# Causal mask of the first score pass moved from the tensor engine to the vector engine's maximum, with the SBUF layout rearranged to make room

A Trainium2 kernel in raw Bass, reviewed for correctness before it was run.

## The reference

~~~python
import numpy as np
import jax
import jax.numpy as jnp
def _softmax(x, axis=-1):
    return jax.nn.softmax(x, axis=axis)
def _gelu(x):
    return jax.nn.gelu(x, approximate=True)
def _silu(x):
    return jax.nn.silu(x)
def _sigmoid(x):
    return jax.nn.sigmoid(x)
def _layernorm(x, axis=-1, eps=1e-05):
    m = jnp.mean(x, axis=axis, keepdims=True)
    v = jnp.var(x, axis=axis, keepdims=True)
    return (x - m) / jnp.sqrt(v + eps)
def _scatter_add(tgt, idx, src, axis=0):
    return tgt.at[idx].add(src)
def _segment_sum(src, seg, n):
    return jax.ops.segment_sum(src, seg, n)
kernel_name = 'mk_seq_postln_d1_jaxref_r8_7b13cb'
def setup_inputs(seed: int=0):
    np.random.seed(seed)
    _w = jnp.asarray
    def _L0_attn_setup():
        import jax, jax.numpy as jnp
        import numpy as np
        B, S, HID = (1, 256, 512)
        NH, NKV = (32, 8)
        HD = HID // NH
        GROUPS = NH // NKV
        ROPE_THETA = 10000.0
        def _rope_cos_sin(seq_len, head_dim, dtype=jnp.float32):
            inv_freq = 1.0 / ROPE_THETA ** (jnp.arange(0, head_dim, 2, dtype=jnp.float32) / head_dim)
            t = jnp.arange(seq_len, dtype=jnp.float32)
            freqs = jnp.outer(t, inv_freq)
            emb = jnp.concatenate([freqs, freqs], axis=-1)
            return (jnp.cos(emb).astype(dtype), jnp.sin(emb).astype(dtype))
        def _rotate_half(x):
            x1, x2 = jnp.split(x, 2, axis=-1)
            return jnp.concatenate([-x2, x1], axis=-1)
        def _apply_rope(x, cos, sin):
            return x * cos[None, None] + _rotate_half(x) * sin[None, None]
        key = jax.random.key(seed)
        k1, k2, k3, k4, k5 = jax.random.split(key, 5)
        return {'hidden_states': jax.random.normal(k1, (B, S, HID), jnp.float32), 'Wq': jax.random.normal(k2, (NH * HD, HID), jnp.float32) * 0.02, 'Wk': jax.random.normal(k3, (NKV * HD, HID), jnp.float32) * 0.02, 'Wv': jax.random.normal(k4, (NKV * HD, HID), jnp.float32) * 0.02, 'Wo': jax.random.normal(k5, (HID, NH * HD), jnp.float32) * 0.02}
    _L0_attn_in = _L0_attn_setup()
    def _L0_ffn_setup():
        import jax, jax.numpy as jnp
        import numpy as np
        HID, INTER = (512, 1792)
        B, S = (2, 256)
        def _binary_diff_weight(w, base):
            d = w - base
            coeff = jnp.mean(jnp.abs(d))
            return base + coeff * jnp.sign(d)
        key = jax.random.key(seed)
        ks = jax.random.split(key, 7)
        return {'hidden_states': jax.random.normal(ks[0], (B, S, HID), dtype=jnp.float32), 'w1': jax.random.normal(ks[1], (INTER, HID), dtype=jnp.float32) * 0.02, 'mean_w1': jax.random.normal(ks[2], (INTER, HID), dtype=jnp.float32) * 0.02, 'w2': jax.random.normal(ks[3], (HID, INTER), dtype=jnp.float32) * 0.02, 'mean_w2': jax.random.normal(ks[4], (HID, INTER), dtype=jnp.float32) * 0.02, 'w3': jax.random.normal(ks[5], (INTER, HID), dtype=jnp.float32) * 0.02, 'mean_w3': jax.random.normal(ks[6], (INTER, HID), dtype=jnp.float32) * 0.02}
    _L0_ffn_in = _L0_ffn_setup()
    _d = {'L0_attn_hidden_states': _L0_attn_in['hidden_states'], 'L0_attn_Wq': _L0_attn_in['Wq'], 'L0_attn_Wk': _L0_attn_in['Wk'], 'L0_attn_Wv': _L0_attn_in['Wv'], 'L0_attn_Wo': _L0_attn_in['Wo'], 'L0_ffn_w1': _L0_ffn_in['w1'], 'L0_ffn_mean_w1': _L0_ffn_in['mean_w1'], 'L0_ffn_w2': _L0_ffn_in['w2'], 'L0_ffn_mean_w2': _L0_ffn_in['mean_w2'], 'L0_ffn_w3': _L0_ffn_in['w3'], 'L0_ffn_mean_w3': _L0_ffn_in['mean_w3']}
    _x0 = _d['L0_attn_hidden_states']
    _d['L0_attn_hidden_states'] = jax.random.normal(jax.random.fold_in(jax.random.key(seed), 1), (4, 512, 512), dtype=_x0.dtype)
    del _x0
    return _d
def reference(L0_attn_hidden_states, L0_attn_Wq, L0_attn_Wk, L0_attn_Wv, L0_attn_Wo, L0_ffn_w1, L0_ffn_mean_w1, L0_ffn_w2, L0_ffn_mean_w2, L0_ffn_w3, L0_ffn_mean_w3):
    def _L0_attn_ref(hidden_states, Wq, Wk, Wv, Wo):
        import jax, jax.numpy as jnp
        import numpy as np
        B, S, HID = (1, 256, 512)
        NH, NKV = (32, 8)
        HD = HID // NH
        GROUPS = NH // NKV
        ROPE_THETA = 10000.0
        def _rope_cos_sin(seq_len, head_dim, dtype=jnp.float32):
            inv_freq = 1.0 / ROPE_THETA ** (jnp.arange(0, head_dim, 2, dtype=jnp.float32) / head_dim)
            t = jnp.arange(seq_len, dtype=jnp.float32)
            freqs = jnp.outer(t, inv_freq)
            emb = jnp.concatenate([freqs, freqs], axis=-1)
            return (jnp.cos(emb).astype(dtype), jnp.sin(emb).astype(dtype))
        def _rotate_half(x):
            x1, x2 = jnp.split(x, 2, axis=-1)
            return jnp.concatenate([-x2, x1], axis=-1)
        def _apply_rope(x, cos, sin):
            return x * cos[None, None] + _rotate_half(x) * sin[None, None]
        bsz, q_len, _ = hidden_states.shape
        q = (hidden_states @ Wq.T).reshape(bsz, q_len, NH, HD).transpose(0, 2, 1, 3)
        k = (hidden_states @ Wk.T).reshape(bsz, q_len, NKV, HD).transpose(0, 2, 1, 3)
        v = (hidden_states @ Wv.T).reshape(bsz, q_len, NKV, HD).transpose(0, 2, 1, 3)
        cos, sin = _rope_cos_sin(q_len, HD, hidden_states.dtype)
        q = _apply_rope(q, cos, sin)
        k = _apply_rope(k, cos, sin)
        k = jnp.repeat(k, GROUPS, axis=1)
        v = jnp.repeat(v, GROUPS, axis=1)
        scale = 1.0 / jnp.sqrt(jnp.asarray(HD, hidden_states.dtype))
        logits = jnp.einsum('bhqd,bhkd->bhqk', q, k) * scale
        causal = jnp.tril(jnp.ones((q_len, q_len), dtype=bool))
        logits = jnp.where(causal[None, None], logits, jnp.finfo(logits.dtype).min)
        attn = jax.nn.softmax(logits, axis=-1)
        out = jnp.einsum('bhqk,bhkd->bhqd', attn, v)
        out = out.transpose(0, 2, 1, 3).reshape(bsz, q_len, NH * HD)
        return out @ Wo.T
    def _L0_ffn_ref(hidden_states, w1, mean_w1, w2, mean_w2, w3, mean_w3):
        import jax, jax.numpy as jnp
        import numpy as np
        HID, INTER = (512, 1792)
        B, S = (2, 256)
        def _binary_diff_weight(w, base):
            d = w - base
            coeff = jnp.mean(jnp.abs(d))
            return base + coeff * jnp.sign(d)
        W1 = _binary_diff_weight(w1, mean_w1)
        W2 = _binary_diff_weight(w2, mean_w2)
        W3 = _binary_diff_weight(w3, mean_w3)
        gate = jnp.einsum('bsh,ih->bsi', hidden_states, W1)
        up = jnp.einsum('bsh,ih->bsi', hidden_states, W3)
        h = jax.nn.silu(gate) * up
        return jnp.einsum('bsi,hi->bsh', h, W2)
    x = L0_attn_hidden_states
    x = _layernorm(x + _L0_attn_ref(x, L0_attn_Wq, L0_attn_Wk, L0_attn_Wv, L0_attn_Wo), axis=-1)
    x = _layernorm(x + _L0_ffn_ref(x, L0_ffn_w1, L0_ffn_mean_w1, L0_ffn_w2, L0_ffn_mean_w2, L0_ffn_w3, L0_ffn_mean_w3), axis=-1)
    return x
_drawn_inputs = setup_inputs
def setup_inputs(seed=0):
    import zlib
    import numpy as np
    out = dict(_drawn_inputs(seed))
    spreads = {}
    factors = {'L0_attn_Wq': 8.0, 'L0_attn_Wk': 8.0}
    for name, (base, spread) in spreads.items():
        noise = np.random.default_rng([zlib.crc32(name.encode()), seed]).standard_normal(out[name].shape)
        drawn = base * np.exp(spread * noise) if base else spread * noise
        out[name] = jnp.asarray(drawn.astype(out[name].dtype))
    for name, factor in factors.items():
        out[name] = (out[name] * factor).astype(out[name].dtype)
    return out
~~~

## The kernel before

This version passed the check below.

Parts that the change does not touch are left out, as marked.

~~~python
from contextlib import ExitStack
import numpy as np
import concourse.bass as bass
from concourse import mybir
F32 = mybir.dt.float32
F32R = mybir.dt.float32r
BF16 = mybir.dt.bfloat16
ALU = mybir.AluOpType
ACT = mybir.ActivationFunctionType
AX_X = mybir.AxisListType.X
P = 128
B, S, D = 4, 512, 512
NH, NKV, HD = 32, 8, 16
GH = NH // NKV
F = 1792
KT = D // P
QT = S // P
NT = F // P
SCALE = float(HD) ** -0.5
EPS = 1e-5
MASKED = -3.0e38
ROWS = 6 * HD
Q_PARTS = (0, 0, 1, 1, 0, 2)
K_PARTS = (0, 1, 0, 1, 2, 0)
U1 = [(0, 0, 4), (1, 0, 2), (1, 2, 2)] + [(t, h, 1) for t in (2, 3) for h in range(GH)]
U2 = [(t, h, 1) for t in (0, 1) for h in range(GH)] + [(2, 0, 2), (2, 2, 2), (3, 0, 4)]
NU = len(U1)
LAST2 = [max(n for n, u in enumerate(U2) if u[0] == t) for t in range(QT)]
LAG = 2
NCO = NT
V_TILE, K_TILE = 5, 4
PROJECT = {0: (V_TILE, "cur"), 1: (2, "cur"), 2: (3, "cur"), 4: (0, "nxt"), 5: (K_TILE, "nxt"), 6: (1, "nxt")}
PROJECT_AT = (3, 5, 7, 8)
TURN = {1: 0, 3: 1}
ROPES = {1: 3, 2: 4, 4: 5, 5: 6, 6: 7}
SPLIT_X = {(2, 10): (0, 1), (3, 9): (2,), (3, 10): (3,)}
FIRST = ((K_TILE, 0), (0, 1), (1, 2))
N_ROPE = 5
OUT_STEP = 4
# ... lines 40 to 92 left out
def layer(nc, xt, x, wqkv, wo, wall, cos, sin, ident, identf, mask, out):
    with ExitStack() as top:
        def sem(name):
            return top.enter_context(nc.semaphore(name))
# ... lines 97 to 162 left out
        PS = top.enter_context(nc.psum_tensor("PS", [P, 8, 512], F32))
        y = top.enter_context(nc.sbuf_tensor("y", [P, B * QT, D], F32))
        idf = top.enter_context(nc.sbuf_tensor("idf", [P, P], F32))
        asum = top.enter_context(nc.sbuf_tensor("asum", [P, 3, NCO], F32))
        csum = top.enter_context(nc.sbuf_tensor("csum", [P, 4], F32))
        coef = top.enter_context(nc.sbuf_tensor("coef", [P, 4], F32))
        onesf = top.enter_context(nc.sbuf_tensor("onesf", [P, P], F32))
        bnst = top.enter_context(nc.sbuf_tensor("bnst", [P, QT, 6], F32))
        mv = top.enter_context(nc.sbuf_tensor("mv", [P, QT, 2], F32))
        sd = top.enter_context(nc.sbuf_tensor("sd", [P, QT], F32))
        mean = top.enter_context(nc.sbuf_tensor("mean", [P, QT], F32))
        shift = top.enter_context(nc.sbuf_tensor("shift", [P, QT], F32))
        rs = top.enter_context(nc.sbuf_tensor("rs", [P, QT], F32))
        BANK_Y = 4
        PAIRS = NT // 2
        UNITS = 2 * B
        def turn_bank(n):
            return n % 2 + (2 if n >= (B - 1) * KT else 0)
        o_dram = nc.dram_tensor("o_dram", (KT, 2 * GH, 2 * HD, S), F32, kind="Internal").ap()
        inv_dram = nc.dram_tensor("inv_dram", (KT, 2 * GH, S), F32, kind="Internal").ap()
        k_dram = nc.dram_tensor("k_dram", (3, HD, NKV, S), BF16, kind="Internal").ap()
        with ExitStack() as ctx:
            def sb(name, shape, dt):
                return ctx.enter_context(nc.sbuf_tensor(name, shape, dt))
            NC = NH * HD + 2 * NKV * HD
            NM = 3 * GH * QT
            woH, woL = sb("woH", [P, KT, D], F32R), sb("woL", [P, KT, D], F32R)
            idb, mk = sb("idb", [P, P], BF16), sb("mk", [P, P], BF16)
            Oe = sb("Oe", [P, S], F32)
            Oc = sb("Oc", [P, KT, S], F32)
            den, inv = sb("den", [P, 2 * GH * S // P], F32), sb("inv", [P, 2 * GH * S // P], F32)
            Inv = sb("Inv", [P, S], F32)
            OH, OL = sb("OH", [P, KT, S], F32R), sb("OL", [P, KT, S], F32R)
            negM = sb("negM", [P, 2, GH, QT], F32)
            negR = sb("negR", [P, GH, QT], F32)
            mp_all = sb("mp", [P, P], BF16)
            mp = mp_all[:, 0:NM].rearrange("p (a h t) -> p a h t", a=3, h=GH)
            mT = sb("mT", [NM, P], BF16)
            with ExitStack() as first:
                def sb1(name, shape, dt):
                    return first.enter_context(nc.sbuf_tensor(name, shape, dt))
                wqH, wqL = sb1("wqH", [P, KT, NC], F32R), sb1("wqL", [P, KT, NC], F32R)
                xH, xL = sb1("xH", [P, KT, S], F32R), sb1("xL", [P, KT, S], F32R)
                xraw = sb1("xraw", [P, 2, S], F32)
                cs, sn = sb1("cs", [P, S], F32), sb1("sn", [P, S], F32)
                vT = sb1("vT", [P, S], F32)
                rp = sb1("rp", [P, 2, S], F32)
                co = sb1("co", [P, 2, 2, 512], F32)
                parts = sb1("parts", [P, 3, S], BF16)
                Qs, Ks = sb1("Qs", [P, NH, S], BF16), sb1("Ks", [P, NKV, S], BF16)
                Pt = sb1("Pt", [P, 2, GH, S], F32)
                V = sb1("V", [P, QT, NKV, 2 * HD], F32)
            XH, XL = sb("XH", [P, KT, B, S], F32R), sb("XL", [P, KT, B, S], F32R)
            Wr, WH, WL = [], [], []
            for i in range(2):
                Wr.append(sb(f"Wr{i}", [P, 3, 2, 512], F32))
                WH.append(sb(f"WH{i}", [P, 3, 512], F32R))
                WL.append(sb(f"WL{i}", [P, 3, 512], F32R))
            sg = sb("sg", [P, 2, S], F32)
            hH, hL = sb("hH", [P, 2, S], F32R), sb("hL", [P, 2, S], F32R)
            hb, hf = sb("hb", [P, S], F32), sb("hf", [P, S], F32)
            raw = Qs[:].rearrange("p h s -> p (h s)").bitcast(F32)
            Q0 = NH * S // 2 - KT * (NC + D)
            raw_q = raw[:, Q0:Q0 + KT * NC].rearrange("p (k n) -> p k n", k=KT)
            raw_o = raw[:, Q0 + KT * NC:].rearrange("p (k n) -> p k n", k=KT)
            def g_bank(parity):
                return PS[:, BANK_G + parity, :]
            def sections(run):
                run.section(Section(0, False, True, True))
                for b in range(1, B - 1):
                    run.section(Section(b, True, True, True))
                run.section(Section(B - 1, True, True, False))
                run.section(Section(B, True, False, False))
            with nc.Block() as block:
                @block.sync
                def _(sp):
                    for k in range(KT):
                        if k < 2:
                            sp.dma_start(xraw[:, k], xt[0, :, k, :]).then_inc(xt_in[k], 16)
                        sp.dma_start(raw_q[:, k], wqkv[:, k]).then_inc(wq_in[k], 16)
                    for k in range(2, KT):
                        sp.wait_ge(xsplit, k - 1)
                        sp.dma_start(xraw[:, k % 2, :], xt[0, :, k, :]).then_inc(xt_in[k % 2], 16)
                    for dst, src in ((cs[:], cos), (sn[:], sin), (idb[:], ident), (mk[:], mask), (idf[:], identf),
                                     (raw_o, wo)):
                        sp.dma_start(dst, src).then_inc(raw_in, 16)
                    def load(i, par):
                        for t in range(3):
                            sp.dma_start(Wr[par][:, t], wall[t, i]).then_inc(w_in[par], 16)
                    def load_xt(b, k):
                        hold(sp, xsplit, b * KT + k - 1, passed)
                        sp.dma_start(xraw[:, k % 2, :], xt[b, :, k, :]).then_inc(xt_in[k % 2], 16)
                    def load_co(b, c):
                        hold(sp, co_abs, b * NCO + c + 1, passed)
                        sp.dma_start(co[:, c % 2], wall[b, c]).then_inc(co_in[c % 2], 16)
                    def stack_q(i, r, part, done):
                        hold(sp, done, r + 1, passed)
                        for n in range(6):
                            if Q_PARTS[n] == part:
                                sp.dma_start(Qs[HD * n:HD * (n + 1), 8 * i:8 * i + 8, :],
                                             parts[:, part, :]).then_inc(q_in[i], 16)
                    def keep_k(r, part, done):
                        hold(sp, done, r + 1, passed)
                        sp.dma_start(k_dram[part], parts[:, part, :]).then_inc(k_kept, 16)
                    def stack_k(b, half):
                        hold(sp, k_kept, b * 48, passed)
                        h = slice(4 * half, 4 * half + 4)
                        for n in range(6):
                            sp.dma_start(Ks[HD * n:HD * (n + 1), h, :], k_dram[K_PARTS[n], :, h, :]).then_inc(k_in[half], 16)
                    def stacks(tile, b, r, part):
                        done = (hi_out, mid_out, lo_out)[part]
                        if tile == K_TILE and isinstance(r, int) and r == 0:
                            sp.wait_ge(done, 1)
                            for n in range(6):
                                if K_PARTS[n] == part:
                                    sp.dma_start(Ks[HD * n:HD * (n + 1), :, :], parts[:, part, :]).then_inc(k_in[0], 16)
                        elif tile == K_TILE:
                            keep_k(r, part, done)
# ... lines 281 to 284 left out
                    def section(sec):
                        b = sec.b
                        for st in range(NKV):
                            if not sec.cur and st == 0:
                                sp.wait_ge(p2_done, (B * NKV - 2) * NU)
                                load(0, 0)
                            if sec.nxt and st < NCO // 2:
# ... lines 292 to 315 left out
                            if m:
                                hold(sp, g_free, m[0] + 3, passed)
                                h = GH * sec.behind(st, 1)[1]
                                sp.dma_start(Qs[ROWS:ROWS + 3, h:h + GH, :], mT[:]).then_inc(max_in, 16)
                            t = sec.tile(st, 4)
                            if t:
# ... lines 322 to 330 left out
                            t = sec.tile(st, 3)
# ... lines 332 to 342 left out
                            t = sec.tile(st, 4)
                            if t:
                                hold(sp, o_norm, t[0] + 1, passed)
                                hold(sp, inv_kept, t[0] * 16 + 16, passed)
                                sp.dma_start(Inv[:], inv_dram[t[1]].unsqueeze(1).broadcast_to([2 * GH, HD, S])
                                             ).then_inc(inv_in, 16)
                            if not sec.cur and st == 4:
# ... lines 350 to 364 left out
                            sp.dma_start(out[B - 1, :, t, :], y[:, (B - 1) * QT + t, :]).then_inc(stored, 16)
                    sp.wait_ge(stored, (B - 1 + QT) * 16)
                @block.gpsimd
                def _(pool):
                    def weight_diff(it, par):
                        pool.wait_ge(w_in[par], (it + 1) * 48)
                        for t in range(3):
                            w = Wr[par][:, t]
                            pool.tensor_tensor(w[:, 0], w[:, 0], w[:, 1], ALU.subtract).then_inc(w_diff, 1)
                    def split_max(g):
                        m = negM[:, g[1] % 2]
                        hold(pool, max_in, g[0] * 16 + 16, passed)
                        hold(pool, p1_free, g[0] * NU + NU + 3, passed)
                        pool.tensor_copy(mp[:, 0], m).then_inc(max_part, 1)
                        pool.wait_ge(max_part, g[0] * 3 + 1)
                        pool.tensor_tensor(negR[:], m, mp[:, 0], ALU.subtract).then_inc(max_part, 1)
                        hold(pool, max_part, g[0] * 3 + 2, passed)
                        pool.tensor_copy(mp[:, 1], negR[:]).then_inc(max_part, 1)
                        pool.wait_ge(max_part, g[0] * 3 + 3)
                        pool.tensor_tensor(mp[:, 2], negR[:], mp[:, 1], ALU.subtract).then_inc(max_split, 1)
                    def rope_add(r, n):
                        pool.wait_ge(g_free, n + 3)
                        pool.tensor_tensor(rp[:, 0], rp[:, 0], rp[:, 1], ALU.add).then_inc(added, 1)
                    def remainder(r):
                        pool.wait_ge(hi_out, r + 1)
                        pool.tensor_tensor(rp[:, 1], rp[:, 0], parts[:, 0], ALU.subtract).then_inc(rest, 1)
                    def low(r):
                        pool.wait_ge(mid_out, r + 1)
                        pool.tensor_tensor(parts[:, 2], rp[:, 1], parts[:, 1], ALU.subtract).then_inc(lo_out, 1)
                    def split_x(b, k):
                        pool.wait_ge(xhigh, b * KT + k + 1)
                        pool.tensor_tensor(xL[:, k], xraw[:, k % 2], xH[:, k].bitcast(F32), ALU.subtract
                                           ).then_inc(xsplit, 1)
                    def diff(b, c):
                        pool.wait_ge(co_in[c % 2], (b * (NCO // 2) + c // 2 + 1) * 16)
                        pool.tensor_tensor(co[:, c % 2, 0], co[:, c % 2, 0], co[:, c % 2, 1],
                                           ALU.subtract).then_inc(co_diff, 1)
                    def section(sec):
                        b = sec.b
                        for st in range(NKV):
# ... lines 405 to 415 left out
                            t = sec.tile(st, 5)
# ... lines 417 to 426 left out
                            if t:
                                pool.wait_ge(o_high, t[0] + 1)
                                pool.tensor_tensor(OL[:, t[1]], Oc[:, t[1]], OH[:, t[1]].bitcast(F32), ALU.subtract
                                                   ).then_inc(o_split, 1)
                            if sec.nxt and st in (2, 3):
# ... lines 432 to 448 left out
                def _(act):
# ... lines 450 to 452 left out
                    def sigmoid(n, par):
                        act.wait_ge(gu_done, n * 2 + 1)
                        act.wait_ge(h_out, n + 1)
                        act.activation(sg[:, par], PS[:, 2 * par, :], ACT.Sigmoid).then_inc(sig_out, 1)
                    def std(b):
                        act.wait_ge(var2_out, b + 1)
                        act.activation(rs[:], sd[:], ACT.Sqrt).then_inc(std2_out, 1)
                        act.wait_ge(shift2_out, b + 1)
                        for t in range(QT if b < B - 1 else 2):
                            yt = y[:, b * QT + t, :]
                            act.activation(yt, yt, ACT.Identity, bias=shift[:, t:t + 1], scale=rs[:, t:t + 1]
                                           ).then_inc(normed, 1)
                    def pair(it, first, last):
                        for u in range(UNITS):
                            i, b = u // B, u % B
# ... lines 468 to 477 left out
                    def turned_high(n):
                        act.wait_ge(t_done, n + 1)
                        act.activation(XH[:, n % KT, n // KT, :], PS[:, turn_bank(n), :], ACT.Copy).then_inc(t_high, 1)
                    def begin_ffn():
                        sigmoid(0, 0)
# ... lines 483 to 489 left out
                    def exp_unit(g, n):
                        t, h, m = U2[n]
                        w = S - P * t
                        act.wait_ge(p2_done, g[0] * NU + n + 1)
                        if h == 0:
                            act.wait_ge(pv_done, g[0] * QT + t + 1)
# ... lines 496 to 498 left out
                    def o_copy(g):
                        act.wait_ge(pv_done, g[0] * QT + QT + 2)
                        act.wait_ge(o_kept, g[0] * 16 + 16)
                        act.activation(Oe[:], PS[:, BANK_O, :], ACT.Copy).then_inc(o_out, 1)
                    def abs_sum(b, c):
                        act.wait_ge(co_diff, b * NCO + c + 1)
# ... lines 505 to 569 left out
                def _(dve):
# ... lines 571 to 575 left out
                    def weights(n3, par, t):
# ... lines 577 to 583 left out
                        dve.tensor_tensor(WL[par][:, t], w[:, 0], WH[par][:, t].bitcast(F32),
                                          ALU.subtract).then_inc(w_out, 1)
                    def silu(n, par):
                        dve.wait_ge(sig_out, n + 1)
# ... lines 588 to 593 left out
                        dve.wait_ge(fchain, a)
                        dve.tensor_tensor(hL[:, par], hf[:], hH[:, par].bitcast(F32), ALU.subtract).then_inc(h_out, 1)
                    def accumulate(n, b):
                        for t in range(QT):
                            yt = y[:, b * QT + t, :]
                            dve.wait_ge(y_done, n * QT + t + 1)
                            dve.wait_ge(y_free, n * QT + t + 1)
                            dve.tensor_tensor(yt, PS[:, BANK_Y + t, :], yt, ALU.add).then_inc(y_free, 1)
                    def norm(n, b):
                        for t in range(QT):
# ... lines 604 to 615 left out
                        if b == B - 1:
                            dve.wait_ge(std2_out, b + 1)
                            for t in (2, 3):
                                yt = y[:, b * QT + t, :]
                                dve.tensor_scalar(yt, yt, mv[:, t, 0:1], rs[:, t:t + 1], ALU.subtract,
                                                  ALU.mult).then_inc(normed_late, 1)
                    def pair(it, first, last):
                        if not first:
                            flinks[:] = [(it - 1) * FCH_PAIR + FCH_START, 0]
                        for u in range(UNITS):
# ... lines 626 to 631 left out
                            if first and u == 0:
                                weights(3, 1, 2)
                            elif b < 3 and not (last and i == 1) and not (first and i == 0):
                                weights(it * 6 + 3 * i + 3, (i + 1) % 2, b)
                            accumulate(n, b)
                            if last and i == 1:
                                norm(n, b)
                        assert first or last or flinks[1] == FCH_PAIR
                        assert not first or flinks[1] == FCH_START
                    FCH_PAIR = 3 * UNITS + 2 * 6
                    FCH_START = 1 + 2 * 3 + 3 + FCH_PAIR
                    def turned_low(n):
                        dve.wait_ge(t_high, n + 1)
                        dve.tensor_tensor(XL[:, n % KT, n // KT, :], PS[:, turn_bank(n), :],
                                          XH[:, n % KT, n // KT, :].bitcast(F32), ALU.subtract).then_inc(t_out, 1)
                    def coefficients():
                        dve.wait_ge(co_abs, 3 * NCO + 2)
                        flink(dve.tensor_reduce(csum[:, 0:3], asum[:], AX_X, ALU.add))
                    def means():
                        dve.wait_ge(coef_ps, 1)
                        dve.tensor_scalar(coef[:, 0:3], PS[:, 0, 0:3], 1.0 / (F * D), None, ALU.mult).then_inc(coef_out, 1)
                        dve.wait_ge(coef_out, 1)
                    def begin_ffn():
# ... lines 655 to 665 left out
                    def rope_products(r, use, i):
                        ps, half = g_bank(use[1]), P // 2
                        if i == 0:
                            dve.wait_ge(g_done, use[0] + 1)
                            if not isinstance(r, int) or r:
                                dve.wait_ge(lo_out, r)
                            dve.tensor_tensor(rp[:, 0], ps, cs[:], ALU.mult)
                        elif i == 1:
                            dve.tensor_tensor(rp[0:half, 1], ps[half:P, :], sn[0:half, :], ALU.mult)
                        else:
                            dve.tensor_tensor(rp[half:P, 1], ps[0:half, :], sn[half:P, :], ALU.mult).then_inc(g_free, 1)
                    def maxima(g, n):
                        t, h, m = U1[n]
                        w = P * (t + 1)
                        dve.wait_ge(p1_done, g[0] * NU + n + 1)
                        dve.tensor_reduce(negM[:, g[1] % 2, h:h + m, t],
                                          PS[:, BANKS_P1[(g[1] * NU + n) % 3], 0:m * w].rearrange("p (m w) -> p m w", m=m),
                                          AX_X, ALU.max, negate=True).then_inc(p1_free, 1)
                    def max_copy(g, use):
                        dve.wait_ge(g_done, use[0] + 1)
                        dve.wait_ge(max_in, g[0] * 16 + 16)
                        dve.tensor_copy(mT[:], g_bank(use[1]).bitcast(BF16)[0:NM, 0:P]).then_inc(g_free, 1)
                    def turn_copy(half, use):
                        dve.wait_ge(g_done, use[0] + 1)
                        dve.tensor_copy(V[:, :, 4 * half:4 * half + 4, 0:HD],
                                        g_bank(use[1])[:, 0:2 * P].rearrange("p (t h d) -> p t h d", t=QT, d=HD)
                                        ).then_inc(g_free, 1)
                    def add_out(b, t, use):
                        yt = y[:, b * QT + t, :]
                        if t == 0:
                            dve.wait_ge(xn_in, B * 16)
                        dve.wait_ge(g_done, use[0] + 1)
                        dve.tensor_tensor(yt, g_bank(use[1]), yt, ALU.add).then_inc(g_free, 1)
                    def statistics(b, t, use):
                        yt = y[:, b * QT + t, :]
                        hold(dve, g_free, use[0] + 3, passed)
                        a = link(dve.bn_stats(bnst[:, t], yt))
                        hold(dve, chain, a, passed)
                        a = link(dve.bn_aggr(mv[:, t], bnst[:, t]))
                        if t == QT - 1:
                            dve.wait_ge(chain, a)
                            dve.tensor_scalar(mean[:], mv[:, :, 0], -1.0, None, ALU.mult)
                            a = link(dve.tensor_scalar(sd[:], mv[:, :, 1], EPS, None, ALU.add))
                            dve.wait_ge(chain, a)
                            dve.reciprocal(sd[:], sd[:]).then_inc(var_out, 1)
                    def first_tile(r, n):
                        for i in range(3):
                            rope_products(r, (n, n % 2), i)
                        dve.wait_ge(g_free, n + 3)
                        dve.tensor_tensor(rp[:, 0], rp[:, 0], rp[:, 1], ALU.add).then_inc(added, 1)
                        dve.wait_ge(hi_out, r + 1)
                        dve.tensor_tensor(rp[:, 1], rp[:, 0], parts[:, 0], ALU.subtract).then_inc(rest, 1)
                        dve.wait_ge(mid_out, r + 1)
                        dve.tensor_tensor(parts[:, 2], rp[:, 1], parts[:, 1], ALU.subtract).then_inc(lo_out, 1)
                    CH_SECTION = 2 * QT + 1
                    CH_FIRST = 2 * KT
                    def section(sec):
# ... lines 723 to 728 left out
                        for st in range(NKV):
                            g = (b * NKV + st, st) if sec.cur else None
                            t = sec.tile(st, 4)
                            for n in range(NU):
# ... lines 733 to 741 left out
                                if n in at and sec.use("out", at[n][0]):
                                    of = at[n][0]
                                    (add_out, statistics)[at[n][1]](b - 1, of - OUT_STEP, sec.use("out", of))
                                    if not sec.cur and n == 2 and of < OUT_STEP + 2:
                                        weights(3, 1, of - OUT_STEP)
                                if n == (4 if st == 7 else 3) and sec.use("max", st):
                                    max_copy(sec.behind(st, 1), sec.use("max", st))
                                if n == 4 and t:
                                    dve.wait_ge(den_in, t[0] * 16 + 16)
# ... lines 751 to 754 left out
                                if not sec.prev and st == 1 and n in (2, 4, 6, 8):
                                    k = n // 2 - 1
                                    a = link(dve.tensor_copy(woH[:, k], raw_o[:, k]))
                                    dve.wait_ge(chain, a)
                                    dve.tensor_tensor(woL[:, k], raw_o[:, k], woH[:, k].bitcast(F32), ALU.subtract
                                                      ).then_inc(wsplit, 1)
                                if sec.nxt and (st, n) in SPLIT_X:
# ... lines 762 to 776 left out
                                        weights(0, 0, n // 2 - KT)
                                    turned_low(n)
                            if not sec.cur and st == 3:
                                begin_ffn()
                            if st == NKV - 1 and sec.prev:
                                dve.wait_ge(std_out, b)
                                for t in (2, 3):
                                    yt = y[:, (b - 1) * QT + t, :]
                                    dve.tensor_scalar(yt, yt, mv[:, t, 0:1], rs[:, t:t + 1], ALU.subtract,
                                                      ALU.mult).then_inc(x1_out, 1)
                        assert not full or links[1] == CH_SECTION
                    dve.memset(V[:], 1.0).then_inc(ready0, 1)
                    dve.memset(Ks[:], 1.0).then_inc(ready0, 1)
                    dve.memset(mp_all[:], 0.0).then_inc(ready0, 1)
                    dve.memset(onesf[:], 1.0).then_inc(ready0, 1)
                    for ring in (g_free, exped, pv_done, co_abs, h_out):
                        dve.sem_inc(ring, 2)
                    for ring, free in ((p1_free, 3), (o_out, 1), (o_norm, 1), (o_kept, 16), (max_in, 16), (o_split, 4),
                                       (y_free, 16)):
                        dve.sem_inc(ring, free)
                    for k in range(KT):
                        high_x(0, k)
                        dve.wait_ge(wq_in[k], 16)
                        a = link(dve.tensor_copy(wqH[:, k], raw_q[:, k]))
                        dve.wait_ge(chain, a)
                        dve.tensor_tensor(wqL[:, k], raw_q[:, k], wqH[:, k].bitcast(F32), ALU.subtract).then_inc(wsplit, 1)
                    dve.wait_ge(raw_in, 6 * 16)
                    dve.wait_ge(wsplit, KT)
                    for n, (_, r) in enumerate(FIRST):
                        first_tile(r, n)
                    sections(Run(dve, section))
                    pair(0, True, False)
                    with dve.Fori(1, PAIRS - 1) as it:
                        pair(it, False, False)
                    pair(PAIRS - 1, False, True)
                @block.tensor
                def _(pe):
                    def three(dst, stH, stL, moH, moL, k, n):
                        pe.matmul(dst, stH, moH, start=(k == 0), stop=False)
                        pe.matmul(dst, stH, moL, start=False, stop=False)
                        return pe.matmul(dst, stL, moH, start=False, stop=(k == n - 1))
                    def gate_up(n, n3, par, wpar, b):
                        pe.wait_ge(h_out, n + 1)
                        for t in range(2):
                            pe.wait_ge(w_out, n3 + t + 1)
                            for k in range(KT):
                                c = slice(P * k, P * (k + 1))
                                m = three(PS[:, 2 * par + t, :], WH[wpar][:, t, c], WL[wpar][:, t, c],
                                          XH[:, k, b, :], XL[:, k, b, :], k, KT)
                            m.then_inc(gu_done, 1)
                    def down(n, n3, par, wpar):
                        pe.wait_ge(h_out, n + 3)
                        pe.wait_ge(w_out, n3 + 3)
                        for t in range(QT):
                            pe.wait_ge(y_free, n * QT + t + 13)
                            c = slice(P * t, P * (t + 1))
                            three(PS[:, BANK_Y + t, :], hH[:, par, c], hL[:, par, c], WH[wpar][:, 2], WL[wpar][:, 2],
                                  0, 1).then_inc(y_done, 1)
                    def pair(it, first, last):
                        for u in range(UNITS):
                            i, n, v = u // B, it * UNITS + u, u + 1
                            if first and u == 0:
                                pass
                            elif v < UNITS:
                                if first and v == B - 1:
                                    turn_last()
                                gate_up(n + 1, it * 6 + 3 * (v // B), v % 2, v // B, v % B)
                            elif not last:
                                gate_up(n + 1, it * 6 + 6, 0, 0, 0)
                            down(n, it * 6 + 3 * i, u % 2, i)
                    def turn_x1(n):
                        k, b = n % KT, n // KT
                        for t in range(QT):
                            m = pe.transpose(PS[:, turn_bank(n), P * t:P * (t + 1)], y[:, b * QT + t, P * k:P * (k + 1)],
                                             idf[:])
                        m.then_inc(t_done, 1)
                    def turn_early(n):
# ... lines 854 to 863 left out
                    def begin_ffn():
                        pe.wait_ge(t_out, (B - 1) * KT)
                        gate_up(0, 0, 0, 0, 0)
                        pe.wait_ge(exped, B * NKV * NU + 2)
                        gate_up(1, 0, 1, 0, 1)
                    def project(b, tile, use, k):
# ... lines 870 to 875 left out
                            m.then_inc(g_done, 1)
                    def turn(half, use, v_use):
                        hold(pe, g_free, use[0] + 1, passed)
                        hold(pe, g_free, v_use + 3, passed)
                        rows = slice(64 * half, 64 * half + 64)
                        for t in range(QT):
                            m = pe.transpose(g_bank(use[1])[:, 64 * t:64 * (t + 1)], vT[rows, P * t:P * (t + 1)],
                                             idf[rows, rows])
                        m.then_inc(g_done, 1)
                    def pass1(g, n):
                        t, h0, m = U1[n]
                        w = P * (t + 1)
                        bank = PS[:, BANKS_P1[(g[1] * NU + n) % 3], :]
                        pe.wait_ge(p1_free, g[0] * NU + n + (3 if g[1] + n == 0 else 1))
                        for i in range(m):
                            pe.matmul(bank[:, i * w:(i + 1) * w], Qs[0:ROWS, GH * g[1] + h0 + i, P * t:P * (t + 1)],
                                      Ks[0:ROWS, g[1], 0:w], start=True, stop=False)
                            last = pe.matmul(bank[:, (i + 1) * w - P:(i + 1) * w], idb[:], mk[:], start=False, stop=True)
                        last.then_inc(p1_done, 1)
                    def max_transpose(g, use):
                        pe.wait_ge(max_split, g[0] + 1)
                        pe.wait_ge(g_free, use[0] + 1)
                        pe.transpose(g_bank(use[1]).bitcast(BF16)[:, 0:P], mp_all[:], idb[:]).then_inc(g_done, 1)
                    def pass2(g, n):
                        t, h0, m = U2[n]
                        w = S - P * t
                        bank = PS[:, BANK_P2 + (g[1] * NU + n) % 2, :]
                        pe.wait_ge(exped, g[0] * NU + n + 1)
                        if n == 0:
                            pe.wait_ge(max_in, g[0] * 16 + 32)
                        for i in range(m):
                            pe.matmul(bank[:, i * w:(i + 1) * w], Ks[0:ROWS + 3, g[1], P * t:P * (t + 1)],
                                      Qs[0:ROWS + 3, GH * g[1] + h0 + i, P * t:S], start=True, stop=False)
                            last = pe.matmul(bank[:, i * w:i * w + P], mk[:], idb[:], start=False, stop=True)
                        last.then_inc(p2_done, 1)
                    def pv(g, t):
                        if t == 0:
                            pe.wait_ge(o_out, g[0] + 1)
                        pe.wait_ge(exped, g[0] * NU + LAST2[t] + 3)
                        for h in range(GH):
                            last = pe.matmul(PS[32 * h:32 * (h + 1), BANK_O, P * t:S], V[:, t, g[1], :],
                                             Pt[:, t % 2, h, P * t:S], start=(t == 0), stop=(t == QT - 1),
                                             tile_position=(0, 32 * h))
                        last.then_inc(pv_done, 1)
                    def project_out(b, t, use, k):
                        if k == 0:
                            pe.wait_ge(g_free, use[0] + 1)
                            if t == 0:
                                pe.wait_ge(wsplit, 2 * KT)
# ... lines 925 to 929 left out
                    def section(sec):
                        b = sec.b
                        for st in range(NKV):
# ... lines 933 to 941 left out
                            up, out_use = sec.use("project", st), sec.use("out", st)
                            for n in range(NU):
                                if g1:
                                    pass1(g1, n)
# ... lines 946 to 954 left out
                                if not sec.cur and st < 2 and n in (2, 4, 6, 8):
                                    m = 4 * st + n // 2 - 1
                                    if m == 0:
                                        pe.wait_ge(p1_free, B * NKV * NU + 3)
                                        pe.wait_ge(x1_out, (B - 1) * QT)
                                    turn_early(m)
# ... lines 961 to 973 left out
                            if not sec.cur and st == 1:
                                pe.wait_ge(fchain, 1)
                                pe.wait_ge(t_out, 2 * KT)
                                pe.matmul(PS[:, 0, 0:3], onesf[:], csum[:, 0:3], start=True, stop=True).then_inc(coef_ps, 1)
                            if not sec.cur and st == 2:
                                pe.wait_ge(coef_out, 1)
# ... lines 980 to 1023 left out
_ORDER = ("xt", "x", "wqkv", "wo", "wall", "cos", "sin", "ident", "identf", "mask")
def kernel(**inputs):
# ... lines 1026 to 1030 left out
    args = [nc.dram_tensor(k, a.shape, mybir.dt.from_np(a.dtype), kind="ExternalInput").ap() for k, a in arrays.items()]
    out = nc.dram_tensor("out", (B, P, QT, D), F32, kind="ExternalOutput").ap()
# ... lines 1033 to 1036 left out
~~~

## The change

The first pass over the scores only needs each row's maximum, so the extra identity-times-mask matmul per head is removed from TensorE. VectorE instead adds the mask while it reads the PSUM bank, negates, and takes the minimum in one `tensor_tensor_reduce`. A wide mask `mkw`, zeros followed by the causal block, serves every row tile through the slice `mkw[:, S - w:S]`. SBUF space comes from making the mask and the discarded elementwise output attention-phase tensors, and from letting `negR` live in the statistics buffer `bnst`.

~~~diff
--- before.py
+++ after.py
@@ -186,16 +186,16 @@
                 return ctx.enter_context(nc.sbuf_tensor(name, shape, dt))
             NC = NH * HD + 2 * NKV * HD
             NM = 3 * GH * QT
             woH, woL = sb("woH", [P, KT, D], F32R), sb("woL", [P, KT, D], F32R)
-            idb, mk = sb("idb", [P, P], BF16), sb("mk", [P, P], BF16)
+            idb = sb("idb", [P, P], BF16)
             Oe = sb("Oe", [P, S], F32)
             Oc = sb("Oc", [P, KT, S], F32)
             den, inv = sb("den", [P, 2 * GH * S // P], F32), sb("inv", [P, 2 * GH * S // P], F32)
             Inv = sb("Inv", [P, S], F32)
             OH, OL = sb("OH", [P, KT, S], F32R), sb("OL", [P, KT, S], F32R)
             negM = sb("negM", [P, 2, GH, QT], F32)
-            negR = sb("negR", [P, GH, QT], F32)
+            negR = bnst[:, :, 0:GH]
             mp_all = sb("mp", [P, P], BF16)
             mp = mp_all[:, 0:NM].rearrange("p (a h t) -> p a h t", a=3, h=GH)
             mT = sb("mT", [NM, P], BF16)
             with ExitStack() as first:
@@ -205,8 +205,11 @@
                 xH, xL = sb1("xH", [P, KT, S], F32R), sb1("xL", [P, KT, S], F32R)
                 xraw = sb1("xraw", [P, 2, S], F32)
                 cs, sn = sb1("cs", [P, S], F32), sb1("sn", [P, S], F32)
                 vT = sb1("vT", [P, S], F32)
+                mkw = sb1("mkw", [P, S], BF16)
+                mk = mkw[:, S - P:S]
+                masked = sb1("masked", [P, 3, S], BF16)
                 rp = sb1("rp", [P, 2, S], F32)
                 co = sb1("co", [P, 2, 2, 512], F32)
                 parts = sb1("parts", [P, 3, S], BF16)
                 Qs, Ks = sb1("Qs", [P, NH, S], BF16), sb1("Ks", [P, NKV, S], BF16)
@@ -242,9 +245,9 @@
                         sp.dma_start(raw_q[:, k], wqkv[:, k]).then_inc(wq_in[k], 16)
                     for k in range(2, KT):
                         sp.wait_ge(xsplit, k - 1)
                         sp.dma_start(xraw[:, k % 2, :], xt[0, :, k, :]).then_inc(xt_in[k % 2], 16)
-                    for dst, src in ((cs[:], cos), (sn[:], sin), (idb[:], ident), (mk[:], mask), (idf[:], identf),
+                    for dst, src in ((cs[:], cos), (sn[:], sin), (idb[:], ident), (mk, mask), (idf[:], identf),
                                      (raw_o, wo)):
                         sp.dma_start(dst, src).then_inc(raw_in, 16)
                     def load(i, par):
                         for t in range(3):
@@ -376,13 +379,13 @@
                         hold(pool, max_in, g[0] * 16 + 16, passed)
                         hold(pool, p1_free, g[0] * NU + NU + 3, passed)
                         pool.tensor_copy(mp[:, 0], m).then_inc(max_part, 1)
                         pool.wait_ge(max_part, g[0] * 3 + 1)
-                        pool.tensor_tensor(negR[:], m, mp[:, 0], ALU.subtract).then_inc(max_part, 1)
+                        pool.tensor_tensor(negR, m, mp[:, 0], ALU.subtract).then_inc(max_part, 1)
                         hold(pool, max_part, g[0] * 3 + 2, passed)
-                        pool.tensor_copy(mp[:, 1], negR[:]).then_inc(max_part, 1)
+                        pool.tensor_copy(mp[:, 1], negR).then_inc(max_part, 1)
                         pool.wait_ge(max_part, g[0] * 3 + 3)
-                        pool.tensor_tensor(mp[:, 2], negR[:], mp[:, 1], ALU.subtract).then_inc(max_split, 1)
+                        pool.tensor_tensor(mp[:, 2], negR, mp[:, 1], ALU.subtract).then_inc(max_split, 1)
                     def rope_add(r, n):
                         pool.wait_ge(g_free, n + 3)
                         pool.tensor_tensor(rp[:, 0], rp[:, 0], rp[:, 1], ALU.add).then_inc(added, 1)
                     def remainder(r):
@@ -677,11 +680,14 @@
                     def maxima(g, n):
                         t, h, m = U1[n]
                         w = P * (t + 1)
                         dve.wait_ge(p1_done, g[0] * NU + n + 1)
-                        dve.tensor_reduce(negM[:, g[1] % 2, h:h + m, t],
-                                          PS[:, BANKS_P1[(g[1] * NU + n) % 3], 0:m * w].rearrange("p (m w) -> p m w", m=m),
-                                          AX_X, ALU.max, negate=True).then_inc(p1_free, 1)
+                        for i in range(m):
+                            bank = PS[:, BANKS_P1[(g[1] * NU + n) % 3], i * w:(i + 1) * w]
+                            least = dve.tensor_tensor_reduce(masked[:, (g[1] * NU + n) % 3, i * w:(i + 1) * w], bank,
+                                                             mkw[:, S - w:S], -1.0, -MASKED,
+                                                             ALU.add, ALU.min, negM[:, g[1] % 2, h + i, t:t + 1])
+                        least.then_inc(p1_free, 1)
                     def max_copy(g, use):
                         dve.wait_ge(g_done, use[0] + 1)
                         dve.wait_ge(max_in, g[0] * 16 + 16)
                         dve.tensor_copy(mT[:], g_bank(use[1]).bitcast(BF16)[0:NM, 0:P]).then_inc(g_free, 1)
@@ -788,8 +794,9 @@
                     dve.memset(V[:], 1.0).then_inc(ready0, 1)
                     dve.memset(Ks[:], 1.0).then_inc(ready0, 1)
                     dve.memset(mp_all[:], 0.0).then_inc(ready0, 1)
                     dve.memset(onesf[:], 1.0).then_inc(ready0, 1)
+                    dve.memset(mkw[:, 0:S - P], 0.0)
                     for ring in (g_free, exped, pv_done, co_abs, h_out):
                         dve.sem_inc(ring, 2)
                     for ring, free in ((p1_free, 3), (o_out, 1), (o_norm, 1), (o_kept, 16), (max_in, 16), (o_split, 4),
                                        (y_free, 16)):
@@ -887,11 +894,10 @@
                         w = P * (t + 1)
                         bank = PS[:, BANKS_P1[(g[1] * NU + n) % 3], :]
                         pe.wait_ge(p1_free, g[0] * NU + n + (3 if g[1] + n == 0 else 1))
                         for i in range(m):
-                            pe.matmul(bank[:, i * w:(i + 1) * w], Qs[0:ROWS, GH * g[1] + h0 + i, P * t:P * (t + 1)],
-                                      Ks[0:ROWS, g[1], 0:w], start=True, stop=False)
-                            last = pe.matmul(bank[:, (i + 1) * w - P:(i + 1) * w], idb[:], mk[:], start=False, stop=True)
+                            last = pe.matmul(bank[:, i * w:(i + 1) * w], Qs[0:ROWS, GH * g[1] + h0 + i, P * t:P * (t + 1)],
+                                             Ks[0:ROWS, g[1], 0:w], start=True, stop=True)
                         last.then_inc(p1_done, 1)
                     def max_transpose(g, use):
                         pe.wait_ge(max_split, g[0] + 1)
                         pe.wait_ge(g_free, use[0] + 1)
@@ -905,9 +911,9 @@
                             pe.wait_ge(max_in, g[0] * 16 + 32)
                         for i in range(m):
                             pe.matmul(bank[:, i * w:(i + 1) * w], Ks[0:ROWS + 3, g[1], P * t:P * (t + 1)],
                                       Qs[0:ROWS + 3, GH * g[1] + h0 + i, P * t:S], start=True, stop=False)
-                            last = pe.matmul(bank[:, i * w:i * w + P], mk[:], idb[:], start=False, stop=True)
+                            last = pe.matmul(bank[:, i * w:i * w + P], mk, idb[:], start=False, stop=True)
                         last.then_inc(p2_done, 1)
                     def pv(g, t):
                         if t == 0:
                             pe.wait_ge(o_out, g[0] + 1)
~~~

## The check

The check is the build for the chip, then a run in the instruction-level simulator with its race detector on. The run must end, and the outputs must be finite and agree with the reference within bounds. The ways it can end:

A. it passes
B. a data race: two accesses to the same memory (SBUF, PSUM or DRAM) that nothing orders, a PSUM bank conflict among them
C. a semaphore race: a wait that different increments can meet, or an increment or clear that is not ordered with a wait and can change what the wait sees
D. deadlock or hang: instructions wait on each other for ever, whether the build finds the cycle, the simulator stops, or the run times out
E. NaN or inf turns up in an output or on the way
F. wrong values: finite, but they differ from the reference by more than the check allows
G. a read of memory that was never written or still holds another tile's data, or an access out of bounds
H. the build refuses the kernel: no space, an operand or instruction that the hardware rules do not allow, or a check of the builder such as low-precision accumulation
I. the chip stops the program with an error

## The review, before the run

**Arithmetic of the new maximum.** `mkw[:, S - w:S]` holds w−128 zeros and then the 128-column mask. That matches the old mask matmul, which added `mk` to the last P columns. (logit + mask)·(−1), reduced by min from 3.0e38, gives −max, provided the scale applies after op0. −3.0e38 plus a logit stays finite in fp32 and in bf16. `negM[:, g[1] % 2, h + i, t:t + 1]` covers the same elements as before.

**Counts.** `p1_free` still rises once per unit, on the last head's instruction. `p1_done` still rises once per unit. `masked` rotates over three slots. PE's wait `g[0] * NU + n + 1` against an initial 3 means unit N−3 is finished, so slot reuse is ordered. The section start uses +3, which covers 88 mod 3 = 1. Safe.

**mkw initialisation.** The memset covers columns 0:384 and the DMA covers 384:512. DVE passes chained waits and `raw_in, 6 * 16` before the first `maxima`. Safe.

**Space.** The tensors shown sum to about 212.5 kB per partition against about 212,800 bytes usable. It is tight but appears to fit.

**mk against XL (least trust).** `mk` used to sit in `ctx`, which lives through both phases. Now it sits in `first`, whose bytes are reused by `XH`, `XL` and the tensors after them.
- Offsets from the start of `first`: wqH and wqL end at 24576, xH and xL at 40960, xraw at 45056, cs and sn at 49152, vT at 51200.
- So `mkw` is 51200–52224, with `mk` at 51968–52224, and `masked` follows to 55296.
- `XL` starts at 32768. `XL[:, 2, 1, :]` is at 32768 + 9·2048 = 51200–53248, exactly over `mk`.
- That slice is written by `turned_low(6)`, since n % KT = 2 and n // KT = 1.

In the last section PE interleaves `turn_early(m)` at `st < 2 and n in (2, 4, 6, 8)`, with `m = 4 * st + n // 2 - 1`. Transpose 6 is therefore issued at st 1, n = 6. With `LAG = 2`, that same step runs `pass2` of group 31. Units 7 to 10 still follow, each reading `mk` in `pe.matmul(bank[:, i * w:i * w + P], mk, idb[:], ...)`.

DVE's write waits only for `t_high`, from ACT's copy after transpose 6. ACT cannot defer all its copies past the exponentials of a step. PE needs the two turn banks back before transposes 2 and 3 of that step, or the engines would block. Unless ACT's seventh copy happens to sit after the exponential of unit 10, nothing orders the write after PE's last mask reads. The old bytes there were `rp`, dead by then.

**negR inside bnst.** Shapes agree: [P, 4, 4] with row stride 6. Pool writes and reads it in `split_max`, between the last `maxima` of one step and `max_copy` at n = 3 (4 at st 7) of the next. DVE writes the same bytes in `dve.bn_stats(bnst[:, t], yt)`.

This is safe only if every `statistics` call falls after `max_copy` and before the step's last maximum. The `at` table is not shown. However, `n == 2 and of < OUT_STEP + 2` proves an entry at n = 2, before `max_copy`. If that entry is a statistics call, Pool and DVE collide in section 1. `statistics` waits only on `g_free`, which says nothing about Pool.

**Other shifted overlaps.**
- `Wr0` at 65536–77824 now covers the tail of `co`, `parts` and Qs heads 0–6. The `p2_done` wait for group 29 covers the heads, and ACT's order covers `co`.
- `Wr1` covers heads 19–30 and presumably loads once pass 2 is over.
- `sg`, `hH`, `hL`, `hb` and `hf` lie over Pt and V, after the final `o_copy`.

These look ordered.

**Remaining risks.** The scale semantics or the builder's acceptance of the new instruction are small risks.

Chances: A 13%, B 74%, C 1%, D 1%, E 2%, F 4%, G 1%, H 4%, I 0%.

Forecast: B

## The result

The version failed with a data race.

~~~text
RaceCondition: Single-core race (core 0)
WRITE(bnst) without proper synchronization with prior op READ(bnst) which is Pool instruction #122, but this WRITE is only synchronized with Pool instructions through #118.
Prior Instruction I-1010 :  PL TensorTensor wait:S[max_part]>=39 out=[dt.bfloat16@mp_set+32:[[128, 128], [1, 16]]] in=[dt.float32@bnst_set:[[24, 128], [6, 4], [1, 4]], dt.bfloat16@mp_set+16:[[128, 128], [1, 16]]] op=AluOpType.subtract  update:S[max_split]++1
Current Instruction I-3364 : DVE BNStats wait:S[g_free]>=32 out=[dt.float32@bnst_set:[[24, 128], [1, 6]]] in=[dt.float32@y_set:[[8192, 128], [1, 512]]]  update:S[chain]++1
~~~

## The repair

A later version passed the same check. Against the failing version:

~~~diff
--- before.py
+++ after.py
@@ -158,62 +158,56 @@
         shift2_out = sem("shift2_out")
         normed = sem("normed")
         normed_late = sem("normed_late")
         stored = sem("stored")
         passed = sem("passed")
         PS = top.enter_context(nc.psum_tensor("PS", [P, 8, 512], F32))
         y = top.enter_context(nc.sbuf_tensor("y", [P, B * QT, D], F32))
         idf = top.enter_context(nc.sbuf_tensor("idf", [P, P], F32))
         asum = top.enter_context(nc.sbuf_tensor("asum", [P, 3, NCO], F32))
-        csum = top.enter_context(nc.sbuf_tensor("csum", [P, 4], F32))
-        coef = top.enter_context(nc.sbuf_tensor("coef", [P, 4], F32))
+        few = top.enter_context(nc.sbuf_tensor("few", [P, 6, QT], F32))
+        csum, coef, sd, mean, shift, rs = (few[:, n] for n in range(6))
         onesf = top.enter_context(nc.sbuf_tensor("onesf", [P, P], F32))
         bnst = top.enter_context(nc.sbuf_tensor("bnst", [P, QT, 6], F32))
         mv = top.enter_context(nc.sbuf_tensor("mv", [P, QT, 2], F32))
-        sd = top.enter_context(nc.sbuf_tensor("sd", [P, QT], F32))
-        mean = top.enter_context(nc.sbuf_tensor("mean", [P, QT], F32))
-        shift = top.enter_context(nc.sbuf_tensor("shift", [P, QT], F32))
-        rs = top.enter_context(nc.sbuf_tensor("rs", [P, QT], F32))
         BANK_Y = 4
         PAIRS = NT // 2
         UNITS = 2 * B
         def turn_bank(n):
             return n % 2 + (2 if n >= (B - 1) * KT else 0)
         o_dram = nc.dram_tensor("o_dram", (KT, 2 * GH, 2 * HD, S), F32, kind="Internal").ap()
         inv_dram = nc.dram_tensor("inv_dram", (KT, 2 * GH, S), F32, kind="Internal").ap()
         k_dram = nc.dram_tensor("k_dram", (3, HD, NKV, S), BF16, kind="Internal").ap()
         with ExitStack() as ctx:
             def sb(name, shape, dt):
                 return ctx.enter_context(nc.sbuf_tensor(name, shape, dt))
             NC = NH * HD + 2 * NKV * HD
             NM = 3 * GH * QT
             woH, woL = sb("woH", [P, KT, D], F32R), sb("woL", [P, KT, D], F32R)
-            idb = sb("idb", [P, P], BF16)
+            idb, mkw = sb("idb", [P, P], BF16), sb("mkw", [P, S], BF16)
+            mk = mkw[:, S - P:S]
             Oe = sb("Oe", [P, S], F32)
             Oc = sb("Oc", [P, KT, S], F32)
             den, inv = sb("den", [P, 2 * GH * S // P], F32), sb("inv", [P, 2 * GH * S // P], F32)
             Inv = sb("Inv", [P, S], F32)
             OH, OL = sb("OH", [P, KT, S], F32R), sb("OL", [P, KT, S], F32R)
             negM = sb("negM", [P, 2, GH, QT], F32)
-            negR = bnst[:, :, 0:GH]
             mp_all = sb("mp", [P, P], BF16)
             mp = mp_all[:, 0:NM].rearrange("p (a h t) -> p a h t", a=3, h=GH)
             mT = sb("mT", [NM, P], BF16)
             with ExitStack() as first:
                 def sb1(name, shape, dt):
                     return first.enter_context(nc.sbuf_tensor(name, shape, dt))
                 wqH, wqL = sb1("wqH", [P, KT, NC], F32R), sb1("wqL", [P, KT, NC], F32R)
                 xH, xL = sb1("xH", [P, KT, S], F32R), sb1("xL", [P, KT, S], F32R)
                 xraw = sb1("xraw", [P, 2, S], F32)
                 cs, sn = sb1("cs", [P, S], F32), sb1("sn", [P, S], F32)
                 vT = sb1("vT", [P, S], F32)
-                mkw = sb1("mkw", [P, S], BF16)
-                mk = mkw[:, S - P:S]
                 masked = sb1("masked", [P, 3, S], BF16)
                 rp = sb1("rp", [P, 2, S], F32)
                 co = sb1("co", [P, 2, 2, 512], F32)
                 parts = sb1("parts", [P, 3, S], BF16)
                 Qs, Ks = sb1("Qs", [P, NH, S], BF16), sb1("Ks", [P, NKV, S], BF16)
                 Pt = sb1("Pt", [P, 2, GH, S], F32)
                 V = sb1("V", [P, QT, NKV, 2 * HD], F32)
             XH, XL = sb("XH", [P, KT, B, S], F32R), sb("XL", [P, KT, B, S], F32R)
             Wr, WH, WL = [], [], []
@@ -374,23 +368,23 @@
                         for t in range(3):
                             w = Wr[par][:, t]
                             pool.tensor_tensor(w[:, 0], w[:, 0], w[:, 1], ALU.subtract).then_inc(w_diff, 1)
                     def split_max(g):
                         m = negM[:, g[1] % 2]
                         hold(pool, max_in, g[0] * 16 + 16, passed)
                         hold(pool, p1_free, g[0] * NU + NU + 3, passed)
                         pool.tensor_copy(mp[:, 0], m).then_inc(max_part, 1)
                         pool.wait_ge(max_part, g[0] * 3 + 1)
-                        pool.tensor_tensor(negR, m, mp[:, 0], ALU.subtract).then_inc(max_part, 1)
+                        pool.tensor_tensor(m, m, mp[:, 0], ALU.subtract).then_inc(max_part, 1)
                         hold(pool, max_part, g[0] * 3 + 2, passed)
-                        pool.tensor_copy(mp[:, 1], negR).then_inc(max_part, 1)
+                        pool.tensor_copy(mp[:, 1], m).then_inc(max_part, 1)
                         pool.wait_ge(max_part, g[0] * 3 + 3)
-                        pool.tensor_tensor(mp[:, 2], negR, mp[:, 1], ALU.subtract).then_inc(max_split, 1)
+                        pool.tensor_tensor(mp[:, 2], m, mp[:, 1], ALU.subtract).then_inc(max_split, 1)
                     def rope_add(r, n):
                         pool.wait_ge(g_free, n + 3)
                         pool.tensor_tensor(rp[:, 0], rp[:, 0], rp[:, 1], ALU.add).then_inc(added, 1)
                     def remainder(r):
                         pool.wait_ge(hi_out, r + 1)
                         pool.tensor_tensor(rp[:, 1], rp[:, 0], parts[:, 0], ALU.subtract).then_inc(rest, 1)
                     def low(r):
                         pool.wait_ge(mid_out, r + 1)
                         pool.tensor_tensor(parts[:, 2], rp[:, 1], parts[:, 1], ALU.subtract).then_inc(lo_out, 1)
~~~

## Which parts matter

Each of these was run through the same check:

- only the part of the repair at lines 167 to 168 (from `csum = top.enter_context(nc.sbuf_tensor("csum", [P, 4], F32))`) of the failing version: failed with a data race, as before
- only the part of the repair at lines 190 to 190 (from `idb = sb("idb", [P, P], BF16)`) of the failing version: was refused by the build ("ValueError: Tensor name 'mkw' already used (TensorDebugInfo(tensor_name='mkw', format='NC', shape=VecI64([128, 512]))) /   line 1040, in kernel: layer(nc, *args, out) /   line 210, in layer: mkw = sb1("mkw", [P, S], BF16)")
- only the part of the repair at lines 383 to 387 (from `pool.tensor_tensor(negR, m, mp[:, 0], ALU.subtract).then_inc(max_part,`) of the failing version: failed with a data race ("RaceCondition: Single-core race (core 0) / WRITE(XL) without proper synchronization with prior op READ(mkw) which is PE instruction #2548, but this WRITE is only synchronized with PE instructions through #2538. / Prior Instruction I-8861 :  PE Matmult out=[dt.float32@PS_set+1792:[[4096, 128], [1, 128]]] in=[dt.bfloat16@idb_set:[[128, 128], [1, 128]], dt.bfloat16@mkw_set+384:[[512, 128], [1, 128]]] start_tensor_calc=False stop_tensor_calc=True tile_size=(128, 128) tile_position=(0, 0)  update:S[p2_done]++1")
- the repair without its part at lines 172 to 175 (from `sd = top.enter_context(nc.sbuf_tensor("sd", [P, QT], F32))`) of the failing version: passed the check
- the repair without its part at lines 197 to 197 (from `negR = bnst[:, :, 0:GH]`) of the failing version: passed the check
- the repair without its part at lines 209 to 210 (from `mkw = sb1("mkw", [P, S], BF16)`) of the failing version: was refused by the build ("ValueError: Tensor name 'mkw' already used (TensorDebugInfo(tensor_name='mkw', format='NC', shape=VecI64([128, 512]))) /   line 1035, in kernel: layer(nc, *args, out) /   line 205, in layer: mkw = sb1("mkw", [P, S], BF16)")

## Why

**The reported race.** `negR = bnst[:, :, 0:GH]` places Pool's scratch inside the buffer of the layer-norm statistics. The message confirms the overlap. Pool reads `bnst` as `[[24, 128], [6, 4], [1, 4]]`, which is the first four of six floats in all four rows. DVE writes `[[24, 128], [1, 6]]` with no offset, which is `bnst[:, 0]`. The Pool instruction is the last one of `split_max`: it writes `mp` at +32 (`mp[:, 2]`) and waits for `max_part` at 39. Since 39 = 3·12 + 3, it belongs to group 12, and 12 = 1·8 + 4 places that group in section 1, step 4. The DVE instruction is `dve.bn_stats(bnst[:, t], yt)` with t = 0.

`split_max` starts once `p1_free` shows that all eleven maxima of its group are done. In the printed lines, the chain that tells DVE that Pool has finished with this group is as follows. `max_split` releases PE's `max_transpose`, its `g_done` releases DVE's `max_copy`, and `max_copy` stands at n = 3 or 4 of the next step. Before `bn_stats`, `statistics` waits only on `g_free`, which in the printed lines DVE's own reads of the G banks raise. The Pool read came first in the run and was still unordered. So this `bn_stats` lies, in DVE's order, after the last maximum of group 12 and before the `max_copy` of that group. The `at` table that places it there is not shown.

**A second race behind it.** With only the Pool lines 383 to 387 repaired, the check failed with `WRITE(XL)` against `READ(mkw)`. `mkw` had been moved into `first`, whose bytes `XH` and `XL` reuse. By the printed sizes `mk` lies at bytes 51968–52224 of that region. `XL[:, 2, 1, :]` covers 51200–53248. PE's instruction raises `p2_done`, so it is the last mask matmul of a `pass2` unit. It writes PS at 1792 = 3·512 + 256, column 256 of bank 3. Column 256 for a last head means t = 2 with two heads, which is unit 8 or 9 of `U2`. In the last section, DVE's writes to `XL` behind the early transposes are not ordered after `pass2`'s remaining reads of the mask. The writing instruction is not printed, so `turned_low(6)` follows from the offsets alone.

**What the repair does.**
- Lines 383 to 387 compute the remainder in place in `m`, half of `negM`, so Pool no longer touches `bnst`. This cures the first race. The half is next written by `maxima` two groups later, after the `max_copy` that already orders Pool's four instructions.
- Allocating `mkw` with `sb` keeps it for both phases, away from `XL`. This cures the second race. No run isolates it: the two runs that split the move both kept the old allocation beside the new one and were refused for a duplicate name. The support is that the race appears with only the Pool lines and is gone in the whole repair.
- Deleting `negR` (line 197) is tidying: without that part the repair still passed.
- `few` holds none of the bytes in either race. Lines 167 to 168 alone failed as before, and the repair without lines 172 to 175 passed. By the printed sizes, padding aside, that variant allocates 160 bytes per partition where the six old tensors took 96, so saved space does not explain why it passed. The repair without lines 167 to 168 was not run.

The smallest repair the evidence supports is the Pool lines plus the move of `mkw` (not run).

## On a chip

Both overlaps could do harm on a chip if the timing falls wrong: `bn_stats` could overwrite a remainder Pool still needs, Pool could spoil statistics before `bn_aggr`, or `XL` values could be read as the mask. This rests on the code and on the Trainium skill's page "Trainium Architecture — The Big Picture", which calls unsynchronised access to the same memory by parallel engines a real hazard. No run shows wrong values.

## The review in hindsight

The forecast B was right, and the review found both races that the runs expose.

The step that decided the reported one is "`statistics` waits only on `g_free`, which says nothing about Pool", with section 1 named as the place. The message bears that out, with group 12 of section 1.

The offset arithmetic for `mk` under `XL[:, 2, 1, :]` was sound. The run with only the Pool lines repaired met that race.

The review's ranking did not match the order of the reports. The review gave `mk` against `XL` the least trust and made `negR` conditional. By its own account the first lies in the last section and the second can strike in section 1, so a run that stops at the first race it meets would be expected to report `negR` first if it was real. The entry at n = 2 showed only that some output work precedes `max_copy`. Whether that work was `statistics` depended on the `at` table, which is left out above, and the review said so.

## What to carry to other kernels

When a change saves space by placing scratch inside another buffer, or by moving a tensor into a region that a later phase reuses, list every engine that touches those bytes and name the wait that orders each pair. A wait on a semaphore that the waiting engine itself raised adds no order against another engine's reads beyond what that engine's own earlier waits gave. Compute the byte offsets of the new layout and compare them with the last reader in the old phase. Look past the first report too: here, curing one overlap uncovered a second.
